# A change to a kernel

A Trainium2 kernel in Tile for eight cores. Each change is traced through the code before it is run; then its result is given, and at the end why.

## The inputs

From the reference program:

~~~python
kernel_name = 'mk_recurrent_d1_jaxref_r8_b316b1'
~~~

The reference program's inputs, by name, type and shape, before any split over the cores:

~~~text
L0_attn_u: bfloat16 [4, 256, 256]
L0_attn_W_in: bfloat16 [1156, 256]
L0_attn_W_conv: bfloat16 [640, 1, 4]
L0_attn_b_conv: bfloat16 [640]
L0_attn_dt_bias: bfloat16 [4]
L0_attn_A_log: bfloat16 [4]
L0_attn_D: bfloat16 [4]
L0_attn_norm_w: bfloat16 [512]
L0_attn_W_out: bfloat16 [256, 512]
L0_ffn_wg: bfloat16 [256, 8]
L0_ffn_fc1_w: bfloat16 [8, 256, 1024]
L0_ffn_fc1_b: bfloat16 [8, 1024]
L0_ffn_fc2_w: bfloat16 [8, 1024, 256]
L0_ffn_fc2_b: bfloat16 [8, 256]
~~~

## The kernel

This version passes the check below. Parts that the changes do not touch are left out, as marked.

~~~python
import numpy as np
import ml_dtypes
import concourse.bass as bass
import concourse.tile as tile
from concourse import mybir
from concourse.libnrt import PhysicalAddress, get_dma_mask_from_physical, logical_to_physical_core_id
BF = mybir.dt.bfloat16
F32 = mybir.dt.float32
ACT = mybir.ActivationFunctionType
ALU = mybir.AluOpType
AX = mybir.AxisListType
ET = mybir.EngineType
GROUPS = [list(range(8))]
def input_shard_spec():
    e8 = ("core_a", "core_b", "hbm")
    return {
        "L0_ffn_fc1_w": (e8, None, None),
        "L0_ffn_fc1_b": (e8, None),
        "L0_ffn_fc2_w": (e8, None, None),
        "L0_ffn_fc2_b": (e8, None),
        "L0_attn_dt_bias": ("hbm",),
        "L0_attn_A_log": ("hbm",),
# ... lines 23 to 25 left out
    }
def route(arm, r):
    chip = arm.logical - arm.logical % 8
    here = logical_to_physical_core_id(arm.logical, arm.node_id_4, trn_type="TRN2")
    there = logical_to_physical_core_id(chip + r, arm.node_id_4, trn_type="TRN2")
    pa = PhysicalAddress.from_phys(there, node_id=arm.node_id_4)
    return dict(pid=pa.pnc, routing_id=pa.rid, dma_engine_mask=get_dma_mask_from_physical(here, there))
def lanes(arm, src, dst):
    chip = arm.logical - arm.logical % 8
    a, b = (logical_to_physical_core_id(chip + r, arm.node_id_4, trn_type="TRN2") for r in (src, dst))
    return get_dma_mask_from_physical(a, b).bit_count()
def kernel(tc, ins, outs):
    nc = tc.nc
    u = ins["L0_attn_u"][:].flatten_outer_dims()
    w_in, w_conv, b_conv = ins["L0_attn_W_in"], ins["L0_attn_W_conv"], ins["L0_attn_b_conv"]
    out = outs[0]
    pt_d = nc.inline_tensor(np.eye(8, dtype=np.float32), name="ptab")
    V, S, G, T = nc.vector, nc.scalar, nc.gpsimd, nc.tensor
    with tc.sbuf_pool(name="sb", bufs=1) as sb, tc.psum_pool(name="ps", bufs=1) as ps:
        def pst(tag, name, shape=(128, 512), dtype=F32):
            return ps.tile(list(shape), dtype, name=name, tag=tag, bufs={"t": 2, "l": 1, "g": 2, "m": 3}[tag])
        def sbt(name, shape, dtype=BF):
            return sb.tile(list(shape), dtype, name=name)
        x = sbt("x", [128, 8, 256])
        ptab = sbt("ptabt", [128, 8], F32)
        xo = sbt("xo", [128, 256])
        wg = sbt("wg", [128, 2, 8])
        winx = sbt("winx", [128, 3, 256])
        winz = sbt("winz", [128, 2, 256])
        wdt = sbt("wdt", [2, 256])
# ... lines 56 to 63 left out
        b1 = sbt("b1", [128, 8])
        b2 = sbt("b2", [128, 256])
        bcv = sbt("bcv", [1, 640])
        ident = sbt("ident", [128, 128])
# ... lines 68 to 82 left out
        bcx = sbt("bcx", [128, 384])
        xr = u.rearrange("(n p) d -> p n d", p=128)
        sy = nc.sync.dma_start
        ysend = [sbt(f"ysend{q}", [128, 8, 128]) for q in range(2)]
        yrecv = [sbt(f"yrecv{q}", [128, 8, 128]) for q in range(2)]
        ssend = sbt("ssend", [128, 260])
        srecv = sbt("srecv", [128, 260])
        full = sbt("full", [128, 8, 256])
        def bc128(ap):
            return ap[:].unsqueeze(0).to_broadcast([128, 2])
        G.memset(b2[:], 0.0)
        with tc.manual_schedule(engines={ET.SP}):
            sy(out=wg[:], in_=ins["L0_ffn_wg"][:, :].rearrange("(k p) e -> p k e", p=128))
            for q in (0, 2):
                sy(out=x[:, 2 * q:2 * q + 2, :], in_=xr[:, 2 * q:2 * q + 2, :])
            sy(out=winx[:, 2, :], in_=w_in[1024:1152, :])
            sy(out=wcv[:], in_=w_conv[:, 0, :].rearrange("(t p) k -> p t k", p=128))
            pid = nc.sync.partition_id()
            par = pid % 2
            sy(out=winx[:, 0:2, :], in_=w_in[bass.ds(par * 256 + 512, 256), :].rearrange("(t p) d -> p t d", p=128))
            sy(out=alog[:], in_=bc128(ins["L0_attn_A_log"]))
            sy(out=dtb[:], in_=bc128(ins["L0_attn_dt_bias"]))
            sy(out=fc1[:], in_=ins["L0_ffn_fc1_w"][0].rearrange("(k p) h -> p k h", p=128))
            sy(out=b1[:], in_=ins["L0_ffn_fc1_b"][0].rearrange("(p m) -> p m", m=8))
            sy(out=bcv[:], in_=b_conv[:].unsqueeze(0))
            sy(out=winz[:], in_=w_in[bass.ds(par * 256, 256), :].rearrange("(t p) d -> p t d", p=128))
            sy(out=nwr[:], in_=ins["L0_attn_norm_w"][:].rearrange("(c p) -> c p", p=128))
            sy(out=wout[:], in_=ins["L0_attn_W_out"][:, :].rearrange("(t p) c -> p t c", p=128))
            sy(out=b2[0:1, :], in_=ins["L0_ffn_fc2_b"][:, :])
            sy(out=fc2[:], in_=ins["L0_ffn_fc2_w"][0].rearrange("(p m) d -> p m d", m=8))
            sy(out=dpar[:], in_=bc128(ins["L0_attn_D"]))
            sy(out=xo[:], in_=u[bass.ds(pid * 128, 128), :])
        ENG = {ET.PE, ET.Activation, ET.DVE, ET.Pool}
        with tc.manual_schedule(engines=ENG):
            for q in (1, 3):
                S.dma_start(out=x[:, 2 * q:2 * q + 2, :], in_=xr[:, 2 * q:2 * q + 2, :])
            S.preload_act_table_set("natural_log_exp_and_others")
            apid = nc.scalar.partition_id()
            apar = apid % 2
            S.dma_start(out=ptab[:], in_=pt_d[bass.ds(apid, 1), :].to_broadcast([128, 8]))
            S.dma_start(out=wdt[:], in_=w_in[bass.ds(apar * 2 + 1152, 2), :])
            V.memset(zero[:], 0.0)
            V.memset(mean_w[:], 1.0 / 256.0)
            V.memset(ones[:], 1.0)
# ... lines 127 to 144 left out
            pp = ppid % 2
            def tri(out_, in_, step, cm, op, fill, n=128):
                G.affine_select(out=out_, in_=in_, pattern=[[step, n]], compare_op=op, fill=fill, base=0, channel_multiplier=cm)
            tri(ident[:], ones[:, 0:128], -1, 1, ALU.is_equal, 0.0)
            G.iota(iota[:], pattern=[[1, 256]], base=-256, channel_multiplier=0, allow_small_or_imprecise_dtypes=True)
            tri(ustr[:], ones[:, 0:128], 1, -1, ALU.is_gt, 0.0)
            tri(lstr[:], ones[:, 0:128], -1, 1, ALU.is_gt, 0.0)
            G.tensor_scalar(out=n256[:], in0=ident[:], scalar1=-256.0, scalar2=None, op0=ALU.mult)
            tri(uif[:], ones[:, 0:128], 1, -1, ALU.is_ge, 0.0)
            t2 = sbt("t2", [128, 2])
            G.tensor_tensor(out=t2[:], in0=ident[:, 0:2], in1=ident[:, 2:4], op=ALU.add)
            G.tensor_tensor(out=t2[:], in0=t2[:], in1=ident[:, 4:6], op=ALU.add)
            sel = sbt("sel", [128, 2, 128])
            G.tensor_copy(out=sel[:], in_=t2[:].unsqueeze(2).to_broadcast([128, 2, 128]))
            G.tensor_scalar(out=maskn[:, 0:128], in0=lstr[:], scalar1=-1e30, scalar2=None, op0=ALU.mult)
            G.tensor_scalar(out=maskn[:, 256:384], in0=lstr[:], scalar1=-1e30, scalar2=None, op0=ALU.mult)
            dz = pst("m", "dz")
            def dummy(n, w=512):
                for _ in range(n):
                    T.matmul(dz[:, 0:w], zero[:, 0:128], zero[:, 0:w], start=True, stop=True)
            dummy(2)
            st = sbt("st", [128, 8, 6], F32)
            xT = sbt("xT", [128, 2, 1024])
            lg_sb = sbt("lgs", [128, 8, 10], F32)
            def x_t(q, e):
                tp = pst("t" if q < 2 else "m", f"xtp{q}", (128, 2, 256), BF)
                for k in range(2):
                    for jj in range(2):
                        T.transpose(tp[:, k, jj * 128:(jj + 1) * 128], x[:, 2 * q + jj, k * 128:(k + 1) * 128], ident[:])
                if e is S:
                    S.copy(out=xT[:, :, q * 256:(q + 1) * 256], in_=tp[:])
                else:
                    V.tensor_copy(out=xT[:, :, q * 256:(q + 1) * 256], in_=tp[:])
            def stats(j):
                V.bn_stats(out=st[:, j, :], in_=x[:, j, :])
            wmp = pst("l", "wmp", (128, 8))
            for k in range(2):
                T.matmul(wmp[:], mean_w[:], wg[:, k, :], start=(k == 0), stop=(k == 1))
            r0 = sbt("r0", [128, 2, 8], F32)
            wgo = sbt("wgo", [128, 2, 3, 8], F32)
            V.tensor_tensor(out=r0[:], in0=wg[:], in1=wmp[:].unsqueeze(1).to_broadcast([128, 2, 8]), op=ALU.subtract)
            V.tensor_copy(out=wgs[:, :, 0, 0:8], in_=r0[:])
            V.tensor_tensor(out=r0[:], in0=r0[:], in1=wgs[:, :, 0, 0:8], op=ALU.subtract)
            V.tensor_copy(out=wgs[:, :, 1, 0:8], in_=r0[:])
            V.tensor_tensor(out=wgs[:, :, 2, 0:8], in0=r0[:], in1=wgs[:, :, 1, 0:8], op=ALU.subtract)
            x_t(0, S)
            stats(0)
            stats(1)
            x_t(1, S)
            x_t(2, V)
            V.tensor_tensor(out=wgo[:], in0=wgs[:, :, :, 0:8],
                            in1=ptab[:].unsqueeze(1).unsqueeze(1).to_broadcast([128, 2, 3, 8]), op=ALU.mult)
            x_t(3, S)
            with nc.allow_low_precision("one-hot sum is exact"):
                V.tensor_reduce(out=wgs[:, :, :, 8:9], in_=wgo[:], axis=AX.X, op=ALU.add)
            stats(2)
            stats(3)
            lg = pst("l", "lg", (128, 8, 30))
            def logits(q):
                for j in (2 * q, 2 * q + 1):
                    for k in range(2):
                        T.matmul(lg[:, j, :], xT[:, k, j * 128:(j + 1) * 128], wgs[:, k].rearrange("p t e -> p (t e)"),
                                 start=(k == 0), stop=(k == 1))
            winT = sbt("winT", [128, 2, 640])
            wdT = sbt("wdT", [128, 2, 2])
            wbp = pst("t", "wbp", (128, 2, 386), BF)
            for q in range(4):
                logits(q)
            for k in range(2):
                T.transpose(wbp[:, k, 384:386], wdt[:, k * 128:(k + 1) * 128], ident[0:2, 0:2])
                T.transpose(wbp[:, k, 256:384], winx[:, 2, k * 128:(k + 1) * 128], ident[:])
            dummy(3)
            wdm = pst("m", "wdm", (128, 2))
            ss = sbt("ss", [128, 4], F32)
            sj = sbt("sj", [128, 256])
            for j in range(4, 8):
                S.activation(out=sj[:], in_=x[:, j, :], func=ACT.Square, accum_out=ss[:, j - 4:j - 3])
            S.copy(out=wdT[:], in_=wbp[:, :, 384:386])
            wdr = sbt("wdr", [128, 2, 2], F32)
            wds = sbt("wds", [128, 2, 2, 2])
            wdmS = sbt("wdmS", [128, 2], F32)
            V.tensor_reduce(out=lg_sb[:], in_=lg[:].rearrange("p n (t e) -> p n e t", t=3), axis=AX.X, op=ALU.add)
            gt = sbt("gt", [128, 8, 8])
            V.tensor_tensor(out=gt[:], in0=lg_sb[:, :, 0:8], in1=lg_sb[:, :, 8:9].to_broadcast([128, 8, 8]), op=ALU.is_gt)
            smv = lg_sb[:, 4:8, 9:10]
            V.tensor_scalar(out=st[:, 4:8, 1:2], in0=smv, scalar1=1.0 / 256.0, scalar2=None, op0=ALU.mult)
            mu = sbt("mu", [128, 8, 1], F32)
            df = sbt("df", [128, 8, 1], F32)
# ... lines 233 to 253 left out
            G.tensor_tensor(out=wdr[:], in0=wdT[:], in1=wdmS[:].unsqueeze(1).to_broadcast([128, 2, 2]), op=ALU.subtract)
            G.tensor_copy(out=wds[:, :, 0, :], in_=wdr[:])
            G.tensor_tensor(out=wds[:, :, 1, :], in0=wdr[:], in1=wds[:, :, 0, :], op=ALU.subtract)
            V.tensor_tensor(out=df[:], in0=st[:, :, 1:2], in1=st[:, :, 4:5], op=ALU.subtract)
            V.tensor_tensor(out=m2[:, 0:4], in0=st[:, 0:4, 2:3], in1=st[:, 0:4, 5:6], op=ALU.add)
            V.tensor_tensor(out=m2[:, 4:8, 0], in0=sm2[:], in1=ss[:], op=ALU.add)
            V.scalar_tensor_tensor(out=df[:], in0=df[:], scalar=64.0, in1=df[:], op0=ALU.mult, op1=ALU.mult)
            V.tensor_tensor(out=mu[:], in0=st[:, :, 1:2], in1=st[:, :, 4:5], op=ALU.add)
            posc = sbt("posc", [128, 8], F32)
            V.tensor_reduce(out=posc[:], in_=pos[:].rearrange("p s n -> p n s"), axis=AX.X, op=ALU.min)
            V.tensor_tensor(out=m2[:], in0=m2[:], in1=df[:], op=ALU.add)
            for k in range(2):
                for t in range(2):
                    T.transpose(wbp[:, k, t * 128:(t + 1) * 128], winx[:, t, k * 128:(k + 1) * 128], ident[:])
            dt_p = pst("m", "dt_p", (128, 2, 4))
            for j in range(2):
                for k in range(2):
                    T.matmul(dt_p[:, j, :], xT[:, k, bass.ds(pb * 256 + j * 128, 128)], wds[:, k].rearrange("p t h -> p (t h)"),
                             start=(k == 0), stop=(k == 1))
            S.activation(out=lv[:], in_=m2[:, :, 0], func=ACT.Ln, scale=1.0 / 256.0, bias=epst[:])
            S.activation(out=rs[:], in_=lv[:], func=ACT.Exp, scale=-0.5)
            aug = sbt("aug", [128, 8, 6])
            S.copy(out=aug[:, :, 0], in_=rs[:])
            S.copy(out=winT[:, :, 256:640], in_=wbp[:, :, 0:384])
            wcx = sbt("wcx", [128, 3, 4])
            S.copy(out=wcx[:, 2, :], in_=wcv[:, 4, :])
            S.copy(out=wcx[:, 0:2, :], in_=wcv[:, bass.ds(apar * 2, 2), :])
            S.copy(out=bcx[0:1, 0:256], in_=bcv[:, bass.ds(apar * 256, 256)])
            S.copy(out=bcx[0:1, 256:384], in_=bcv[:, 512:640])
            aexp = sbt("aexp", [128, 2], F32)
            S.activation(out=aexp[:], in_=alog[:], func=ACT.Exp)
            P = sbt("P", [128, 8, 256])
            def onehot(e, j):
                e.tensor_scalar(out=P[:, j, :], in0=iota[:], scalar1=posc[:, j:j + 1], scalar2=None, op0=ALU.is_equal)
            dps = [pst("g", f"dp{i}", (128, 256)) for i in range(2)]
            PT = sbt("PT", [128, 2, 1024])
            ptp = [pst("t" if i == 0 else "m", f"ptp{i}", (128, 1024), BF) for i in range(2)]
            def p_t(j):
                for i in range(2):
                    T.transpose(ptp[i][:, j * 128:(j + 1) * 128], P[:, j, i * 128:(i + 1) * 128], ident[:])
            def disp(j):
                for i in range(2):
                    T.matmul(dps[i][:], P[:, j, i * 128:(i + 1) * 128], x[:, j, :], start=(j == 0), stop=(j == 7))
# ... lines 297 to 305 left out
            onehot(V, 3)
            V.tensor_tensor(out=aug[:, :, 1], in0=rs[:], in1=aug[:, :, 0], op=ALU.subtract)
            V.tensor_copy(out=aug[:, :, 2], in_=nmr[:])
            onehot(V, 4)
            V.tensor_tensor(out=aug[:, :, 3], in0=nmr[:], in1=aug[:, :, 2], op=ALU.subtract)
            onehot(V, 5)
            onehot(V, 6)
            V.tensor_reduce(out=m1[:], in_=lg_sb[:, :, 0:8], axis=AX.X, op=ALU.max)
            V.tensor_reduce(out=v22(dv0), in_=dt_p[:].rearrange("p j (t h) -> p j h t", t=2), axis=AX.X, op=ALU.add)
            V.tensor_tensor(out=qd[:], in0=lg_sb[:, :, 0:9], in1=m1[:].unsqueeze(2).to_broadcast([128, 8, 9]), op=ALU.subtract)
            V.tensor_tensor(out=v22(dv), in0=v22(dv0), in1=rs[:, bass.ds(vb * 2, 2)].unsqueeze(2).to_broadcast([128, 2, 2]), op=ALU.mult)
            V.tensor_tensor(out=qd[:], in0=qd[:], in1=rs[:].unsqueeze(2).to_broadcast([128, 8, 9]), op=ALU.mult)
            V.tensor_tensor(out=v22(dv), in0=v22(dv), in1=dtb[:].unsqueeze(1).to_broadcast([128, 2, 2]), op=ALU.add)
            V.scalar_tensor_tensor(out=da[:], in0=dv[:], scalar=-1.0, in1=dv[:], op0=ALU.mult, op1=ALU.min)
            for j in range(6):
                disp(j)
            sl_p = pst("l", "sl_p", (128, 2, 4))
            for i in range(2):
                for jj in range(8):
                    T.matmul(sl_p[:, i, :], P[:, jj, i * 128:(i + 1) * 128], aug[:, jj, 0:4], start=(jj == 0), stop=(jj == 7))
            disp(6)
            disp(7)
            sl = sbt("sl", [128, 4], F32)
            ex = sbt("ex", [128, 8, 9], F32)
            S.activation(out=de[:], in_=da[:], func=ACT.Exp)
            dn = sbt("dn", [128, 2, 256])
            V.tensor_scalar(out=du[:], in0=de[:], scalar1=1.0, scalar2=None, op0=ALU.add)
            V.tensor_reduce(out=sl[:], in_=sl_p[:].rearrange("p i (a t) -> p (i a) t", t=2), axis=AX.X, op=ALU.add)
            V.tensor_scalar(out=dn[:, 0, :], in0=dps[0][:], scalar1=sl[:, 0:1], scalar2=sl[:, 1:2], op0=ALU.mult, op1=ALU.add)
            S.activation(out=ex[:], in_=qd[:], func=ACT.Exp)
            S.activation(out=dl[:], in_=du[:], func=ACT.Ln)
            S.activation(out=dn[:, 1, :], in_=dps[1][:], func=ACT.Identity, scale=sl[:, 2:3], bias=sl[:, 3:4])
            S.preload_act_table_set("gelu_and_others")
            for j in range(5):
                p_t(j)
            dT = sbt("dT", [128, 2, 256])
            dtp = pst("t", "dtp", (128, 2, 256), BF)
            for i in range(2):
                for k in range(2):
                    T.transpose(dtp[:, k, i * 128:(i + 1) * 128], dn[:, i, k * 128:(k + 1) * 128], ident[:])
            xnm = sbt("xnm", [128, 2, 256])
            def own_norm(j):
                V.tensor_scalar(out=xnm[:, j, :], in0=x[:, bass.ds(vb * 2 + j, 1), :].rearrange("p a f -> p (a f)"),
                                scalar1=rs[:, bass.ds(vb * 2 + j, 1)], scalar2=nmr[:, bass.ds(vb * 2 + j, 1)],
                                op0=ALU.mult, op1=ALU.add)
            own_norm(0)
            V.tensor_copy(out=dT[:], in_=dtp[:])
            own_norm(1)
            b1f = sbt("b1f", [128, 8], F32)
            G.tensor_copy(out=b1f[:], in_=b1[:])
            diag = sbt("diag", [128, 12, 128])
            def mk_diag(t0, t1):
                n = (t1 - t0) * 4
                G.tensor_tensor(out=diag[:, t0 * 4:t1 * 4], in0=ident[:].unsqueeze(1).to_broadcast([128, n, 128]),
                                in1=wcx[:, t0:t1].rearrange("p t k -> p (t k)").unsqueeze(2).to_broadcast([128, n, 128]), op=ALU.mult)
            mk_diag(2, 3)
            mk_diag(0, 2)
            G.memset(full[:], 0.0)
            mtp = pst("m", "mtp", (128, 2, 2, 128), BF)
            zs = sbt("zs", [128, 2, 256])
            zt = sbt("zt", [128, 2, 256])
            wzp = pst("m", "wzp", (128, 2, 256), BF)
            xmT = sbt("xmT", [128, 2, 256])
            def mamba_t():
                for j in range(2):
                    for k in range(2):
                        T.transpose(mtp[:, k, j, :], xnm[:, j, k * 128:(k + 1) * 128], ident[:])
                for k in range(2):
                    for t in range(2):
                        T.transpose(wzp[:, k, t * 128:(t + 1) * 128], winz[:, t, k * 128:(k + 1) * 128], ident[:])
            def softplus():
                V.tensor_scalar(out=dd[:], in0=du[:], scalar1=-1.0, scalar2=1e-30, op0=ALU.add, op1=ALU.add)
                V.tensor_copy(out=PT[:, 0, :], in_=ptp[0][:])
                V.reciprocal(out=dr[:], in_=dd[:])
                V.tensor_copy(out=xmT[:], in_=mtp[:].rearrange("p k j l -> p k (j l)"))
                V.tensor_copy(out=PT[:, 1, :], in_=ptp[1][:])
                V.tensor_tensor(out=dr[:], in0=dr[:], in1=de[:], op=ALU.mult)
                V.tensor_copy(out=winT[:, :, 0:256], in_=wzp[:])
                V.scalar_tensor_tensor(out=dq[:], in0=dl[:], scalar=1e-30, in1=dr[:], op0=ALU.add, op1=ALU.mult)
                V.scalar_tensor_tensor(out=dt[:], in0=dv[:], scalar=0.0, in1=dq[:], op0=ALU.max, op1=ALU.add)
                V.scalar_tensor_tensor(out=adt[:], in0=v22(dt), scalar=-1.0,
                                       in1=aexp[:].unsqueeze(1).to_broadcast([128, 2, 2]), op0=ALU.mult, op1=ALU.mult)
            adt = sbt("adt", [128, 2, 2], F32)
            def proj(ts):
                xp = pst("m", f"xp{ts[0]}", (128, 2, 256))
                for i, t in enumerate(ts):
                    for k in range(2):
                        T.matmul(xp[:, i, :], winT[:, k, 256 + t * 128:384 + t * 128], xmT[:, k, :], start=(k == 0), stop=(k == 1))
                V.tensor_copy(out=xpre[:, ts[0]:ts[0] + len(ts), 4:260], in_=xp[:, 0:len(ts), :])
# ... lines 395 to 397 left out
            hT = sbt("hT", [128, 8, 256])
            def ffn1(mm):
                hp = pst("g", f"hp{mm}", (128, 2, 256))
                for i in range(2):
                    m = mm * 2 + i
                    for k in range(2):
                        T.matmul(hp[:, i, :], fc1[:, k, m:1024:8], dT[:, k, :], start=(k == 0), stop=(k == 1))
                for i in range(2):
                    m = mm * 2 + i
                    S.activation(out=hT[:, m, :], in_=hp[:, i, :], func=ACT.Gelu, bias=b1f[:, m:m + 1])
            ffn1(0)
            for j in range(5, 8):
                p_t(j)
            ffn1(1)
            mamba_t()
            softplus()
            ffn1(2)
            ffn1(3)
            proj((2,))
            proj((0, 1))
            ads = sbt("ads", [128, 2, 3, 2])
            ar = sbt("ar", [128, 2, 2], F32)
            G.tensor_copy(out=ads[:, :, 0, :], in_=adt[:])
            G.tensor_tensor(out=ar[:], in0=adt[:], in1=ads[:, :, 0, :], op=ALU.subtract)
            G.tensor_copy(out=ads[:, :, 1, :], in_=ar[:])
            G.tensor_tensor(out=ads[:, :, 2, :], in0=ar[:], in1=ads[:, :, 1, :], op=ALU.subtract)
            e8 = sbt("e8", [128, 8, 8], F32)
            for j in range(8):
                V.max(out=e8[:, j, :], in_=ex[:, j, 0:8])
            z8 = sbt("z8", [128, 8], F32)
            V.tensor_reduce(out=z8[:], in_=ex[:, :, 0:8], axis=AX.X, op=ALU.add)
            p1 = sbt("p1", [128, 8], F32)
            gs = sbt("gs", [128, 8], F32)
            ga = sbt("ga", [128, 8], F32)
            cown = sbt("cown", [128, 2, 2], F32)
            nwc = sbt("nwc", [128, 2], F32)
            zp = pst("m", "zp", (128, 2, 256))
            for t in range(2):
                for k in range(2):
                    T.matmul(zp[:, t, :], winT[:, k, t * 128:(t + 1) * 128], xmT[:, k, :], start=(k == 0), stop=(k == 1))
            nw_p = pst("t", "nw_p", (128, 2), BF)
            T.transpose(nw_p[:], nwr[:], ident[0:2, 0:2])
            wop = pst("t", "wop", (128, 2, 256), BF)
            for c in range(2):
                for t in range(2):
                    T.transpose(wop[:, c, t * 128:(t + 1) * 128], wout[:, t, c * 128:(c + 1) * 128], ident[:])
            cc_p = pst("l", "cc_p", (128, 2, 3, 2))
            av = lambda j: ads[:, j].rearrange("p t h -> p (t h)")
            T.matmul(cc_p[:, 0].rearrange("p t h -> p (t h)"), uif[:], av(0), start=True, stop=True)
            T.matmul(cc_p[:, 1].rearrange("p t h -> p (t h)"), uif[:], av(1), start=True, stop=False)
            T.matmul(cc_p[:, 1].rearrange("p t h -> p (t h)"), ones[:, 0:128], av(0), start=False, stop=True)
            V.reciprocal(out=p1[:], in_=z8[:])
            V.tensor_tensor(out=gs[:], in0=e8[:, :, 0], in1=e8[:, :, 1], op=ALU.add)
            V.tensor_scalar(out=nwc[:], in0=nw_p[:], scalar1=128.0 ** 0.5, scalar2=None, op0=ALU.mult)
            V.tensor_tensor(out=gs[:], in0=gs[:], in1=p1[:], op=ALU.mult)
            V.tensor_tensor(out=ga[:], in0=ex[:, :, 8], in1=p1[:], op=ALU.mult)
            V.tensor_reduce(out=cown[:], in_=cc_p[:].rearrange("p j t h -> p j h t"), axis=AX.X, op=ALU.add)
            V.tensor_scalar(out=gs[:], in0=gs[:], scalar1=1e-9, scalar2=None, op0=ALU.max)
            S.activation(out=zt[:], in_=zp[:], func=ACT.Tanh, scale=0.5)
            V.reciprocal(out=gs[:], in_=gs[:])
            V.scalar_tensor_tensor(out=zs[:], in0=zt[:], scalar=1.0, in1=zp[:], op0=ALU.add, op1=ALU.mult)
            V.tensor_tensor(out=ga[:], in0=ga[:], in1=gs[:], op=ALU.mult)
            csv = csb[:, :, 0:6].rearrange("p j (t h) -> p j t h", t=3)
            cr1 = sbt("cr1", [128, 2, 2], F32)
            bias = sbt("bias", [128, 2, 2], F32)
            G.tensor_copy(out=csv[:, :, 0, :], in_=cown[:])
            G.tensor_tensor(out=cr1[:], in0=cown[:], in1=csv[:, :, 0, :], op=ALU.subtract)
            G.tensor_copy(out=csv[:, :, 1, :], in_=cr1[:])
            G.tensor_tensor(out=csv[:, :, 2, :], in0=cr1[:], in1=csv[:, :, 1, :], op=ALU.subtract)
            G.tensor_scalar(out=bias[:], in0=cown[:], scalar1=-1.0, scalar2=None, op0=ALU.mult)
            dph = sbt("dph", [128, 2], F32)
            G.tensor_scalar(out=dph[:], in0=dpar[:], scalar1=0.5, scalar2=None, op0=ALU.mult)
            dI = sbt("dI", [128, 2, 128])
            G.tensor_tensor(out=dI[:], in0=ident[:].unsqueeze(1).to_broadcast([128, 2, 128]),
                            in1=dph[:].unsqueeze(2).to_broadcast([128, 2, 128]), op=ALU.mult)
            bcp = pst("m", "bcp", (128, 256))
            for k in range(4):
                T.matmul(bcp[:], diag[:, 8 + k, :], xpre[:, 2, 1 + k:257 + k], start=(k == 0), stop=False)
            T.matmul(bcp[:], bcx[:, 256:384], ones[:], start=False, stop=True)
            cp = pst("m", "cp", (128, 2, 256))
            for t in range(2):
                for k in range(4):
                    T.matmul(cp[:, t, :], diag[:, t * 4 + k, :], xpre[:, t, 1 + k:257 + k], start=(k == 0), stop=False)
                T.matmul(cp[:, t, :], bcx[:, t * 128:(t + 1) * 128], ones[:], start=False, stop=True)
            S.activation(out=th[:, 2, :], in_=bcp[:], func=ACT.Tanh, scale=0.5)
            V.tensor_copy(out=aug[:, :, 4], in_=ga[:])
            V.tensor_tensor(out=aug[:, :, 5], in0=ga[:], in1=aug[:, :, 4], op=ALU.subtract)
            for i in range(2):
                V.scalar_tensor_tensor(out=bc[:, i, :], in0=th[i * 64:(i + 1) * 64, 2, :], scalar=1.0, in1=bcp[i * 64:(i + 1) * 64, :],
                                       op0=ALU.add, op1=ALU.mult)
            woT = sbt("woT", [128, 2, 256])
            for c in range(2):
# ... lines 490 to 493 left out
            for i in range(2):
                for j in range(8):
                    T.matmul(gc_p[:, i, :], P[:, j, i * 128:(i + 1) * 128], aug[:, j, 4:6], start=(j == 0), stop=(j == 7))
            ct_p = pst("t", "ct_p", (128, 2, 128), BF)
            for j in range(2):
                T.transpose(ct_p[:, j, :], csb[:, j], ident[:])
# ... lines 500 to 504 left out
            eo = sbt("eo", [128, 2, 256])
            def ffn2(i):
                ep = pst("g", f"ep{i}", (128, 256))
                T.matmul(ep[:], ones[:, 0:128], b2[:], start=True, stop=False)
                for m in range(8):
                    T.matmul(ep[:], hT[:, m, i * 128:(i + 1) * 128], fc2[:, m, :], start=False, stop=(m == 7))
                if i == 0:
                    V.tensor_scalar(out=eo[:, i, :], in0=ep[:], scalar1=gc[:, i:i + 1], scalar2=None, op0=ALU.mult)
                else:
                    S.activation(out=eo[:, i, :], in_=ep[:], func=ACT.Copy, scale=gc[:, i:i + 1])
# ... lines 515 to 520 left out
            E = sbt("E", [128, 2, 384])
# ... lines 522 to 532 left out
            xtk = sbt("xtk", [128, 4, 128])
            V.tensor_tensor(out=xtk[:], in0=xkp[:], in1=dt[:].unsqueeze(2).to_broadcast([128, 4, 128]), op=ALU.mult)
            ffn2(1)
            MT = sbt("MT", [128, 2, 384])
# ... lines 537 to 539 left out
            for h in range(2):
                T.matmul(y_p[:, h, :], dI[:, h, :], xc[:, h, :], start=True, stop=False)
                T.matmul(y_p[:, h, :], xtk[:, h, :], MT[:, h, 0:256], start=False, stop=False)
                T.matmul(y_p[:, h, 128:256], xtk[:, 2 + h, :], MT[:, h, 256:384], start=False, stop=True)
            gT = sbt("gT", [128, 2, 256])
            V.tensor_tensor(out=gT[:], in0=y_p[:], in1=zs[:], op=ALU.mult)
            def scatter(q):
                ev = [(0, 4, "g", S), (4, 6, "g", S), (6, 8, "t", V)]
                for a, b, tag, e in ev:
                    yp = pst(tag, f"yp{q}{a}", (128, b - a, 128))
                    for j in range(a, b):
                        for c in range(2):
                            T.matmul(yp[:, j - a, :], PT[:, c, j * 128:(j + 1) * 128], eo[:, c, q * 128:(q + 1) * 128],
                                     start=(c == 0), stop=(c == 1))
                    if e is V:
                        V.tensor_copy(out=ysend[q][:, a:b, :], in_=yp[:])
                    else:
                        S.copy(out=ysend[q][:, a:b, :], in_=yp[:])
            gsq = sbt("gsq", [128, 2, 256])
            scatter(0)
            V.tensor_tensor(out=gsq[:], in0=gT[:], in1=gT[:], op=ALU.mult)
            so_p = pst("m", "so_p", (128, 256))
            mo_p = pst("t", "mo_p", (128, 1))
            for c in range(2):
                T.matmul(so_p[:], gT[:, c, bass.ds((1 - pp) * 128, 128)], woT[:, c, :], start=(c == 0), stop=(c == 1))
            S.copy(out=ssend[:, 0:256], in_=so_p[:])
            scatter(1)
            for c in range(2):
                T.matmul(mo_p[:], gsq[:, c, bass.ds((1 - pp) * 128, 128)], ones[:, 0:1], start=(c == 0), stop=(c == 1))
            V.memset(ssend[:, 258:260], 0.0)
            V.tensor_copy(out=ssend[:, 256:257], in_=mo_p[:])
            V.tensor_tensor(out=ssend[:, 257:258], in0=mo_p[:], in1=ssend[:, 256:257], op=ALU.subtract)
        with tc.collective(replica_groups=GROUPS, shared_outs=[yrecv[0][:], yrecv[1][:], srecv[:]], sems=4, stream="a") as cc:
            ya, yb, pair, done = cc.sems
            n = cc.remote_dma_broadcast_einops(yrecv[0][:], ysend[0][:], remote_sem=ya, rearrange="R p S f -> S p R f")
            for arm in tc.SwitchCoreId([ET.Pool]):
# ... lines 576 to 624 left out
~~~

## The check

Each version is built for the chip and then run in the instruction-level simulator with its race detector on. The run must end, and the outputs must be finite and agree with the reference within bounds. A version can fail by a data race, a semaphore race, a deadlock, NaN or inf, wrong values, a read of memory that it has not written, or a refusal by the build. The simulator fills memory that was never written with NaN and refuses most reads of bytes that still belong to an earlier tile. Tile gives a tile its slot at its first write; tiles of one tag take their slots in the order in which the code first writes them, while other ready work may be reordered; a deadlock over slots is found when the kernel is built. The race detector takes semaphore waits and drains, with what follows from them, as order. Queue order serves between TensorE's matmuls and transposes, except in the row-tile case below; on another engine it does not order a compute instruction's write after an earlier compute instruction's read, whatever the distance. It also counts as data races, when nothing orders them, two engines on one PSUM bank and 32-partition quadrant, reads included; two matmuls from different row tiles of one tiling mode into one bank and quadrant; and two Pool instructions in which different Q7 cores both read or both write the same 16 partitions, the cores being counted from each operand's start partition. A wait on an engine's compute instruction covers its earlier compute instructions. Most reads of SBUF or PSUM bytes last written under another tensor's name are refused, padding included.

## Change 1, to the kernel above

~~~diff
--- before.py
+++ after.py
@@ -92,13 +92,14 @@
             return ap[:].unsqueeze(0).to_broadcast([128, 2])
         G.memset(b2[:], 0.0)
         with tc.manual_schedule(engines={ET.SP}):
-            sy(out=wg[:], in_=ins["L0_ffn_wg"][:, :].rearrange("(k p) e -> p k e", p=128))
-            for q in (0, 2):
+            for q in range(4):
                 sy(out=x[:, 2 * q:2 * q + 2, :], in_=xr[:, 2 * q:2 * q + 2, :])
+            pid = nc.sync.partition_id()
+            sy(out=ptab[:], in_=pt_d[bass.ds(pid, 1), :].to_broadcast([128, 8]))
+            par = pid % 2
+            sy(out=wdt[:], in_=w_in[bass.ds(par * 2 + 1152, 2), :])
             sy(out=winx[:, 2, :], in_=w_in[1024:1152, :])
             sy(out=wcv[:], in_=w_conv[:, 0, :].rearrange("(t p) k -> p t k", p=128))
-            pid = nc.sync.partition_id()
-            par = pid % 2
             sy(out=winx[:, 0:2, :], in_=w_in[bass.ds(par * 256 + 512, 256), :].rearrange("(t p) d -> p t d", p=128))
             sy(out=alog[:], in_=bc128(ins["L0_attn_A_log"]))
             sy(out=dtb[:], in_=bc128(ins["L0_attn_dt_bias"]))
@@ -114,13 +115,10 @@
             sy(out=xo[:], in_=u[bass.ds(pid * 128, 128), :])
         ENG = {ET.PE, ET.Activation, ET.DVE, ET.Pool}
         with tc.manual_schedule(engines=ENG):
-            for q in (1, 3):
-                S.dma_start(out=x[:, 2 * q:2 * q + 2, :], in_=xr[:, 2 * q:2 * q + 2, :])
             S.preload_act_table_set("natural_log_exp_and_others")
+            S.dma_start(out=wg[:], in_=ins["L0_ffn_wg"][:, :].rearrange("(k p) e -> p k e", p=128))
             apid = nc.scalar.partition_id()
             apar = apid % 2
-            S.dma_start(out=ptab[:], in_=pt_d[bass.ds(apid, 1), :].to_broadcast([128, 8]))
-            S.dma_start(out=wdt[:], in_=w_in[bass.ds(apar * 2 + 1152, 2), :])
             V.memset(zero[:], 0.0)
             V.memset(mean_w[:], 1.0 / 256.0)
             V.memset(ones[:], 1.0)
@@ -158,6 +156,8 @@
             G.tensor_copy(out=sel[:], in_=t2[:].unsqueeze(2).to_broadcast([128, 2, 128]))
             G.tensor_scalar(out=maskn[:, 0:128], in0=lstr[:], scalar1=-1e30, scalar2=None, op0=ALU.mult)
             G.tensor_scalar(out=maskn[:, 256:384], in0=lstr[:], scalar1=-1e30, scalar2=None, op0=ALU.mult)
+            notme = sbt("notme", [128, 8], F32)
+            G.tensor_scalar(out=notme[:], in0=ptab[:], scalar1=-1.0, scalar2=1.0, op0=ALU.mult, op1=ALU.add)
             dz = pst("m", "dz")
             def dummy(n, w=512):
                 for _ in range(n):
@@ -177,19 +177,19 @@
                     V.tensor_copy(out=xT[:, :, q * 256:(q + 1) * 256], in_=tp[:])
             def stats(j):
                 V.bn_stats(out=st[:, j, :], in_=x[:, j, :])
+            x_t(0, S)
             wmp = pst("l", "wmp", (128, 8))
             for k in range(2):
                 T.matmul(wmp[:], mean_w[:], wg[:, k, :], start=(k == 0), stop=(k == 1))
             r0 = sbt("r0", [128, 2, 8], F32)
             wgo = sbt("wgo", [128, 2, 3, 8], F32)
+            stats(0)
+            stats(1)
             V.tensor_tensor(out=r0[:], in0=wg[:], in1=wmp[:].unsqueeze(1).to_broadcast([128, 2, 8]), op=ALU.subtract)
             V.tensor_copy(out=wgs[:, :, 0, 0:8], in_=r0[:])
             V.tensor_tensor(out=r0[:], in0=r0[:], in1=wgs[:, :, 0, 0:8], op=ALU.subtract)
             V.tensor_copy(out=wgs[:, :, 1, 0:8], in_=r0[:])
             V.tensor_tensor(out=wgs[:, :, 2, 0:8], in0=r0[:], in1=wgs[:, :, 1, 0:8], op=ALU.subtract)
-            x_t(0, S)
-            stats(0)
-            stats(1)
             x_t(1, S)
             x_t(2, V)
             V.tensor_tensor(out=wgo[:], in0=wgs[:, :, :, 0:8],
@@ -199,6 +199,7 @@
                 V.tensor_reduce(out=wgs[:, :, :, 8:9], in_=wgo[:], axis=AX.X, op=ALU.add)
             stats(2)
             stats(3)
+            dummy(1, 256)
             lg = pst("l", "lg", (128, 8, 30))
             def logits(q):
                 for j in (2 * q, 2 * q + 1):
@@ -213,7 +214,7 @@
             for k in range(2):
                 T.transpose(wbp[:, k, 384:386], wdt[:, k * 128:(k + 1) * 128], ident[0:2, 0:2])
                 T.transpose(wbp[:, k, 256:384], winx[:, 2, k * 128:(k + 1) * 128], ident[:])
-            dummy(3)
+            dummy(4)
             wdm = pst("m", "wdm", (128, 2))
             ss = sbt("ss", [128, 4], F32)
             sj = sbt("sj", [128, 256])
@@ -266,10 +267,6 @@
                 for t in range(2):
                     T.transpose(wbp[:, k, t * 128:(t + 1) * 128], winx[:, t, k * 128:(k + 1) * 128], ident[:])
             dt_p = pst("m", "dt_p", (128, 2, 4))
-            for j in range(2):
-                for k in range(2):
-                    T.matmul(dt_p[:, j, :], xT[:, k, bass.ds(pb * 256 + j * 128, 128)], wds[:, k].rearrange("p t h -> p (t h)"),
-                             start=(k == 0), stop=(k == 1))
             S.activation(out=lv[:], in_=m2[:, :, 0], func=ACT.Ln, scale=1.0 / 256.0, bias=epst[:])
             S.activation(out=rs[:], in_=lv[:], func=ACT.Exp, scale=-0.5)
             aug = sbt("aug", [128, 8, 6])
@@ -287,7 +284,6 @@
                 e.tensor_scalar(out=P[:, j, :], in0=iota[:], scalar1=posc[:, j:j + 1], scalar2=None, op0=ALU.is_equal)
             dps = [pst("g", f"dp{i}", (128, 256)) for i in range(2)]
             PT = sbt("PT", [128, 2, 1024])
-            ptp = [pst("t" if i == 0 else "m", f"ptp{i}", (128, 1024), BF) for i in range(2)]
             def p_t(j):
                 for i in range(2):
                     T.transpose(ptp[i][:, j * 128:(j + 1) * 128], P[:, j, i * 128:(i + 1) * 128], ident[:])
@@ -310,6 +306,14 @@
             V.tensor_tensor(out=aug[:, :, 3], in0=nmr[:], in1=aug[:, :, 2], op=ALU.subtract)
             onehot(V, 5)
             onehot(V, 6)
+            for j in range(4):
+                disp(j)
+            for j in range(2):
+                for k in range(2):
+                    T.matmul(dt_p[:, j, :], xT[:, k, bass.ds(pb * 256 + j * 128, 128)], wds[:, k].rearrange("p t h -> p (t h)"),
+                             start=(k == 0), stop=(k == 1))
+            disp(4)
+            disp(5)
             V.tensor_reduce(out=m1[:], in_=lg_sb[:, :, 0:8], axis=AX.X, op=ALU.max)
             V.tensor_reduce(out=v22(dv0), in_=dt_p[:].rearrange("p j (t h) -> p j h t", t=2), axis=AX.X, op=ALU.add)
             V.tensor_tensor(out=qd[:], in0=lg_sb[:, :, 0:9], in1=m1[:].unsqueeze(2).to_broadcast([128, 8, 9]), op=ALU.subtract)
@@ -317,8 +321,6 @@
             V.tensor_tensor(out=qd[:], in0=qd[:], in1=rs[:].unsqueeze(2).to_broadcast([128, 8, 9]), op=ALU.mult)
             V.tensor_tensor(out=v22(dv), in0=v22(dv), in1=dtb[:].unsqueeze(1).to_broadcast([128, 2, 2]), op=ALU.add)
             V.scalar_tensor_tensor(out=da[:], in0=dv[:], scalar=-1.0, in1=dv[:], op0=ALU.mult, op1=ALU.min)
-            for j in range(6):
-                disp(j)
             sl_p = pst("l", "sl_p", (128, 2, 4))
             for i in range(2):
                 for jj in range(8):
@@ -336,6 +338,7 @@
             S.activation(out=dl[:], in_=du[:], func=ACT.Ln)
             S.activation(out=dn[:, 1, :], in_=dps[1][:], func=ACT.Identity, scale=sl[:, 2:3], bias=sl[:, 3:4])
             S.preload_act_table_set("gelu_and_others")
+            ptp = [pst("t" if i == 0 else "l", f"ptp{i}", (128, 1024), BF) for i in range(2)]
             for j in range(5):
                 p_t(j)
             dT = sbt("dT", [128, 2, 256])
@@ -343,6 +346,21 @@
             for i in range(2):
                 for k in range(2):
                     T.transpose(dtp[:, k, i * 128:(i + 1) * 128], dn[:, i, k * 128:(k + 1) * 128], ident[:])
+            b1f = sbt("b1f", [128, 8], F32)
+            G.tensor_copy(out=b1f[:], in_=b1[:])
+            diag = sbt("diag", [128, 12, 128])
+            def mk_diag(t0, t1):
+                n = (t1 - t0) * 4
+                G.tensor_tensor(out=diag[:, t0 * 4:t1 * 4], in0=ident[:].unsqueeze(1).to_broadcast([128, n, 128]),
+                                in1=wcx[:, t0:t1].rearrange("p t k -> p (t k)").unsqueeze(2).to_broadcast([128, n, 128]), op=ALU.mult)
+            mk_diag(2, 3)
+            oth = sbt("oth", [128, 8, 8], F32)
+            om = sbt("om", [128, 8], F32)
+            z8 = sbt("z8", [128, 8], F32)
+            gs = sbt("gs", [128, 8], F32)
+            ga = sbt("ga", [128, 8], F32)
+            G.tensor_tensor(out=oth[:], in0=ex[:, :, 0:8], in1=notme[:].unsqueeze(1).to_broadcast([128, 8, 8]), op=ALU.mult)
+            mk_diag(0, 2)
             xnm = sbt("xnm", [128, 2, 256])
             def own_norm(j):
                 V.tensor_scalar(out=xnm[:, j, :], in0=x[:, bass.ds(vb * 2 + j, 1), :].rearrange("p a f -> p (a f)"),
@@ -351,15 +369,14 @@
             own_norm(0)
             V.tensor_copy(out=dT[:], in_=dtp[:])
             own_norm(1)
-            b1f = sbt("b1f", [128, 8], F32)
-            G.tensor_copy(out=b1f[:], in_=b1[:])
-            diag = sbt("diag", [128, 12, 128])
-            def mk_diag(t0, t1):
-                n = (t1 - t0) * 4
-                G.tensor_tensor(out=diag[:, t0 * 4:t1 * 4], in0=ident[:].unsqueeze(1).to_broadcast([128, n, 128]),
-                                in1=wcx[:, t0:t1].rearrange("p t k -> p (t k)").unsqueeze(2).to_broadcast([128, n, 128]), op=ALU.mult)
-            mk_diag(2, 3)
-            mk_diag(0, 2)
+            V.tensor_reduce(out=z8[:], in_=ex[:, :, 0:8], axis=AX.X, op=ALU.add)
+            V.tensor_reduce(out=om[:], in_=oth[:], axis=AX.X, op=ALU.max)
+            V.tensor_tensor(out=gs[:], in0=ex[:, :, 8], in1=om[:], op=ALU.add)
+            V.scalar_tensor_tensor(out=gs[:], in0=z8[:], scalar=1e-9, in1=gs[:], op0=ALU.mult, op1=ALU.max)
+            V.reciprocal(out=gs[:], in_=gs[:])
+            V.tensor_tensor(out=ga[:], in0=ex[:, :, 8], in1=gs[:], op=ALU.mult)
+            G.tensor_copy(out=aug[:, :, 4], in_=ga[:])
+            G.tensor_tensor(out=aug[:, :, 5], in0=ga[:], in1=aug[:, :, 4], op=ALU.subtract)
             G.memset(full[:], 0.0)
             mtp = pst("m", "mtp", (128, 2, 2, 128), BF)
             zs = sbt("zs", [128, 2, 256])
@@ -378,7 +395,6 @@
                 V.tensor_copy(out=PT[:, 0, :], in_=ptp[0][:])
                 V.reciprocal(out=dr[:], in_=dd[:])
                 V.tensor_copy(out=xmT[:], in_=mtp[:].rearrange("p k j l -> p k (j l)"))
-                V.tensor_copy(out=PT[:, 1, :], in_=ptp[1][:])
                 V.tensor_tensor(out=dr[:], in0=dr[:], in1=de[:], op=ALU.mult)
                 V.tensor_copy(out=winT[:, :, 0:256], in_=wzp[:])
                 V.scalar_tensor_tensor(out=dq[:], in0=dl[:], scalar=1e-30, in1=dr[:], op0=ALU.add, op1=ALU.mult)
@@ -411,6 +427,7 @@
             ffn1(1)
             mamba_t()
             softplus()
+            S.copy(out=PT[:, 1, :], in_=ptp[1][:])
             ffn1(2)
             ffn1(3)
             proj((2,))
@@ -421,14 +438,6 @@
             G.tensor_tensor(out=ar[:], in0=adt[:], in1=ads[:, :, 0, :], op=ALU.subtract)
             G.tensor_copy(out=ads[:, :, 1, :], in_=ar[:])
             G.tensor_tensor(out=ads[:, :, 2, :], in0=ar[:], in1=ads[:, :, 1, :], op=ALU.subtract)
-            e8 = sbt("e8", [128, 8, 8], F32)
-            for j in range(8):
-                V.max(out=e8[:, j, :], in_=ex[:, j, 0:8])
-            z8 = sbt("z8", [128, 8], F32)
-            V.tensor_reduce(out=z8[:], in_=ex[:, :, 0:8], axis=AX.X, op=ALU.add)
-            p1 = sbt("p1", [128, 8], F32)
-            gs = sbt("gs", [128, 8], F32)
-            ga = sbt("ga", [128, 8], F32)
             cown = sbt("cown", [128, 2, 2], F32)
             nwc = sbt("nwc", [128, 2], F32)
             zp = pst("m", "zp", (128, 2, 256))
@@ -446,17 +455,10 @@
             T.matmul(cc_p[:, 0].rearrange("p t h -> p (t h)"), uif[:], av(0), start=True, stop=True)
             T.matmul(cc_p[:, 1].rearrange("p t h -> p (t h)"), uif[:], av(1), start=True, stop=False)
             T.matmul(cc_p[:, 1].rearrange("p t h -> p (t h)"), ones[:, 0:128], av(0), start=False, stop=True)
-            V.reciprocal(out=p1[:], in_=z8[:])
-            V.tensor_tensor(out=gs[:], in0=e8[:, :, 0], in1=e8[:, :, 1], op=ALU.add)
             V.tensor_scalar(out=nwc[:], in0=nw_p[:], scalar1=128.0 ** 0.5, scalar2=None, op0=ALU.mult)
-            V.tensor_tensor(out=gs[:], in0=gs[:], in1=p1[:], op=ALU.mult)
-            V.tensor_tensor(out=ga[:], in0=ex[:, :, 8], in1=p1[:], op=ALU.mult)
             V.tensor_reduce(out=cown[:], in_=cc_p[:].rearrange("p j t h -> p j h t"), axis=AX.X, op=ALU.add)
-            V.tensor_scalar(out=gs[:], in0=gs[:], scalar1=1e-9, scalar2=None, op0=ALU.max)
             S.activation(out=zt[:], in_=zp[:], func=ACT.Tanh, scale=0.5)
-            V.reciprocal(out=gs[:], in_=gs[:])
             V.scalar_tensor_tensor(out=zs[:], in0=zt[:], scalar=1.0, in1=zp[:], op0=ALU.add, op1=ALU.mult)
-            V.tensor_tensor(out=ga[:], in0=ga[:], in1=gs[:], op=ALU.mult)
             csv = csb[:, :, 0:6].rearrange("p j (t h) -> p j t h", t=3)
             cr1 = sbt("cr1", [128, 2, 2], F32)
             bias = sbt("bias", [128, 2, 2], F32)
@@ -480,8 +482,6 @@
                     T.matmul(cp[:, t, :], diag[:, t * 4 + k, :], xpre[:, t, 1 + k:257 + k], start=(k == 0), stop=False)
                 T.matmul(cp[:, t, :], bcx[:, t * 128:(t + 1) * 128], ones[:], start=False, stop=True)
             S.activation(out=th[:, 2, :], in_=bcp[:], func=ACT.Tanh, scale=0.5)
-            V.tensor_copy(out=aug[:, :, 4], in_=ga[:])
-            V.tensor_tensor(out=aug[:, :, 5], in0=ga[:], in1=aug[:, :, 4], op=ALU.subtract)
             for i in range(2):
                 V.scalar_tensor_tensor(out=bc[:, i, :], in0=th[i * 64:(i + 1) * 64, 2, :], scalar=1.0, in1=bcp[i * 64:(i + 1) * 64, :],
                                        op0=ALU.add, op1=ALU.mult)
@@ -543,6 +543,10 @@
                 T.matmul(y_p[:, h, 128:256], xtk[:, 2 + h, :], MT[:, h, 256:384], start=False, stop=True)
             gT = sbt("gT", [128, 2, 256])
             V.tensor_tensor(out=gT[:], in0=y_p[:], in1=zs[:], op=ALU.mult)
+            gsq = sbt("gsq", [128, 2, 256])
+            so_p = pst("m", "so_p", (128, 256))
+            mo_p = pst("t", "mo_p", (128, 1))
+            V.tensor_tensor(out=gsq[:], in0=gT[:], in1=gT[:], op=ALU.mult)
             def scatter(q):
                 ev = [(0, 4, "g", S), (4, 6, "g", S), (6, 8, "t", V)]
                 for a, b, tag, e in ev:
@@ -555,20 +559,16 @@
                         V.tensor_copy(out=ysend[q][:, a:b, :], in_=yp[:])
                     else:
                         S.copy(out=ysend[q][:, a:b, :], in_=yp[:])
-            gsq = sbt("gsq", [128, 2, 256])
             scatter(0)
-            V.tensor_tensor(out=gsq[:], in0=gT[:], in1=gT[:], op=ALU.mult)
-            so_p = pst("m", "so_p", (128, 256))
-            mo_p = pst("t", "mo_p", (128, 1))
             for c in range(2):
                 T.matmul(so_p[:], gT[:, c, bass.ds((1 - pp) * 128, 128)], woT[:, c, :], start=(c == 0), stop=(c == 1))
             S.copy(out=ssend[:, 0:256], in_=so_p[:])
-            scatter(1)
             for c in range(2):
                 T.matmul(mo_p[:], gsq[:, c, bass.ds((1 - pp) * 128, 128)], ones[:, 0:1], start=(c == 0), stop=(c == 1))
             V.memset(ssend[:, 258:260], 0.0)
             V.tensor_copy(out=ssend[:, 256:257], in_=mo_p[:])
             V.tensor_tensor(out=ssend[:, 257:258], in0=mo_p[:], in1=ssend[:, 256:257], op=ALU.subtract)
+            scatter(1)
         with tc.collective(replica_groups=GROUPS, shared_outs=[yrecv[0][:], yrecv[1][:], srecv[:]], sems=4, stream="a") as cc:
             ya, yb, pair, done = cc.sems
             n = cc.remote_dma_broadcast_einops(yrecv[0][:], ysend[0][:], remote_sem=ya, rearrange="R p S f -> S p R f")
~~~

### Trace

1. Hunks in order.
- SP block: all four `x` loads on SP, plus `ptab` and `wdt`; `pid`/`par` move up; `wg` leaves.
- ENG head: the ScalarE `x`, `ptab`, `wdt` loads go; `wg` is loaded there.
- Pool: new `notme` [128,8] F32 from `ptab`.
- `x_t(0, S)` moves before `wmp`; `stats(0)`, `stats(1)` move before `r0`.
- `dummy(1, 256)` is added before `lg`; `dummy(3)` becomes `dummy(4)` (`dz`, tag m).
- The `dt_p` matmuls (tag m) move after `disp(3)`; `disp(0..5)` move before the `m1` reduce.
- `ptp` moves down; `ptp1` goes from tag m to tag l.
- `b1f`, `diag`, `mk_diag` move before `own_norm`; new `oth`, `om`; `z8`, `gs`, `ga` move up.
- New gate arithmetic; `aug` columns 4 and 5 move from VectorE to Pool.
- The `PT[:, 1, :]` copy moves from VectorE to ScalarE, after `softplus()`.
- `e8`, `p1` and the old gate lines go.
- `gsq`, `so_p`, `mo_p` are declared earlier; `scatter(1)` moves last.

2. Loads. `for q in range(4)` gives x[:, 0:2], 2:4, 4:6, 6:8: all eight row blocks once. `pid = nc.sync.partition_id()` stands before `bass.ds(pid, 1)` and `bass.ds(par * 2 + 1152, 2)`, and each index is formed on the engine issuing the load. `apar` remains for `wcv[:, bass.ds(apar * 2, 2), :]`. Readers of `ptab`, `wdt`, `wg` and `x` all come later in code than the loads, so Tile gives each a wait on the DMA. The Trainium skill's DMA page says completion is not FIFO per issuing engine; is queue order relied on anywhere? No: every destination is disjoint, and consumers wait on completion.

3. `notme = ptab * -1 + 1`. `ptab` is a row of `np.eye(8)` broadcast to 128 partitions, so `notme` is 0 at the own expert and 1 elsewhere. Operands are SBUF, which Pool may reach, and all start at partition 0, so core k handles the same 16 partitions throughout.

4. Front of the PE queue: x_t(0), wmp, x_t(1), x_t(2), x_t(3), dummy, lg. Tag l has one slot: wmp, then lg. lg's first write waits for the `r0` subtract that reads wmp. On VectorE that subtract stands after stats(0) and stats(1), which need only `x`. Tag t: xtp0, xtp1, then wbp, which waits for a ScalarE evacuation. Tag m: dz, xtp2, xtp3; wdm waits for an evacuated xtp. Does the extra `dummy` prolong dz? Its last printed use is still the dummy call before `wdm`, and dz already had its slot, so no new wait appears. The width 256 lies inside `zero[:, 0:512]`, already read by default-width dummies.

5. `dt_p`. Writers: four matmuls, after disp(0..3). The only printed reader is the `v22(dv0)` reduce, still later in code than the matmuls. Its operand `wds` is finished by Pool much earlier. disp groups 0 and 1 are open in the two g banks meanwhile: could `start=True` in dt_p clear their bits? The PSUM page confines that clearing to the bank holding the output; dt_p is in an m bank and `dps` are in g banks. Within dt_p, j=0 stops before j=1 starts, and they use columns 0-3 and 4-7. Lines 297 to 305 are left out; nothing printed suggests a dt_p read there.

6. disp order: j = 0, 1, 2, 3, 4, 5, then sl_p, 6, 7. start at j=0, stop at j=7, each once. PE waits for P[:, j], made by one-hots that do not wait on disp. No cycle.

7. `ptp1` on tag l. Order of first writes up to cc_p: wmp, lg, pos, sl_p, ptp1, cc_p. Trip p_t(0) on PE waits for VectorE's `sl` reduce, which needs sl_p matmuls already earlier on PE. `p_t` runs for j = 0..4 and then 5..7, every column of 1024 once, and all calls follow the new `ptp` line. Size: 1024 bf16 = 2048 bytes, one bank. Release: `S.copy(out=PT[:, 1, :], in_=ptp[1][:])`. On ScalarE this follows the gelus of ffn1(0) and ffn1(1), both of which precede it on PE. Could PE block before feeding it? p_t(5..7) stand between ffn1(0) and ffn1(1) and need no new slot. After it come hp2 and hp3, each waiting for older gelus on g. cc_p on l then waits for that copy, which depends on nothing after p_t(7) and ffn1(1). The slot chain closes. Lines 395 to 397, before the ffn1 calls, are left out; no printed line shows a tag l tile there.

8. Tags t and m afterwards. ptp0 takes a t slot, and dtp the one freed by `winT[:, :, 256:640]`. nw_p and wop wait for the PT0 copy and the dT copy, both earlier on VectorE. Tag m loses ptp1, so mtp, wzp and xp meet less pressure. A ScalarE copy reading bf16 PSUM into SBUF is legal: PSUM reads are allowed at any dtype. PT1's first reader is `scatter(0)`.

9. Gate values. oth is ex with the own column zeroed; om is the best other; gs = own + om. For a token that keeps the own expert in its top two, the two largest are exactly own and best other, so gs equals e8[0]+e8[1]. Old: (own/z) / max(sum/z, 1e-9). New: own / max(z·1e-9, sum). These are equal algebraically. What of a token outside the top two? Its ga differs, but its P row should be zero: `gt` counts greater logits, and `posc` feeds the `is_equal` one-hot. The intermediate position lines are left out, though dispatch itself depends on that. ga stays finite, since the largest ex is about 1 and so gs is positive: either own is the maximum or om is.

10. New cross-engine chain: ScalarE writes `ex`; Pool does b1f, mk_diag(2,3), oth; VectorE does own_norm(0), dT, own_norm(1), z8, om (waits for oth), gs, ga; Pool then does aug 4 and aug 5. Is there a cycle? Pool's mk_diag(0,2) between needs only ident and wcx. VectorE needs nothing from Pool's aug lines. dtp, which VectorE awaits for dT, needs dn, made before. `gs` is read and written in place elementwise. The chain ends at the `aug[:, j, 4:6]` matmuls, well after. Both aug columns have all 8 positions written, and sl_p reads columns 0:4, which are disjoint. The second Pool instruction reads aug 4 on the same cores that wrote it.

11. Removed names: printed uses of `e8` and `p1` are gone with their definitions. `z8`, `gs`, `ga` are defined before use.

12. Tail. PE order: scatter(0) (yp00, yp04 on g, yp06 on t), so_p, mo_p on t, scatter(1). VectorE order: gsq, yp06 copy, memset, two mo_p reads, yp16 copy. yp16's slot waits at most for the yp06 copy or the mo_p reads, all earlier on VectorE than its own copy. gsq is written before mo_p's matmuls in code. ScalarE: two copies, the so_p copy, two copies, in PE order. The early `pst` calls cost nothing, since slots go at first write. Tiles live at the same time occupy different banks, and a tile in a reused slot waits for the earlier tile's evacuation, so evacuations do not collide with PE writes into other tiles.

13. Space: e8 (256 bytes) and p1 (32) go; oth (256), om and notme (32 each) come. Growth is 32 bytes per partition.

14. Weighing. No fault was followed to a failure. The riskiest new access is the ScalarE read of `ptp[1]` on the single l slot between sl_p and cc_p; it closes through `V.tensor_reduce(out=sl[:]...)` before it, and the `S.copy` of PT1 ahead of cc_p's first matmul. What remains open is the left-out lines. The forecast is that the version passes.

Verdict before the run: it passes the check (chance of passing: 87 in 100).

### Result

The version passed the check.

## Why change 1 passed

A near version read memory that it had not written, or went out of bounds:

~~~text
concourse.bass_interp.WorkerFailure: Worker process crashed during simulation: 1 (exit code 1), 2 (exit code 1), 3 (exit code 1), 4 (exit code 1), 5 (exit code 1), 6 (exit code 1), 7 (exit code 1), 8 (exit code 1)
Worker 1 raised RuntimeError: Attempt to read data for psum tensor dt_p_337 (id: 11) accessed memory that's potentially conflicting with
- xtp3_248 (line 46, id: 6)
(The other workers' errors are in this exception's `raised`, and on stderr.)
~~~

From that version to this one:

~~~diff
--- before.py
+++ after.py
@@ -307,11 +307,4 @@
             onehot(V, 5)
             onehot(V, 6)
-            V.tensor_reduce(out=m1[:], in_=lg_sb[:, :, 0:8], axis=AX.X, op=ALU.max)
-            V.tensor_reduce(out=v22(dv0), in_=dt_p[:].rearrange("p j (t h) -> p j h t", t=2), axis=AX.X, op=ALU.add)
-            V.tensor_tensor(out=qd[:], in0=lg_sb[:, :, 0:9], in1=m1[:].unsqueeze(2).to_broadcast([128, 8, 9]), op=ALU.subtract)
-            V.tensor_tensor(out=v22(dv), in0=v22(dv0), in1=rs[:, bass.ds(vb * 2, 2)].unsqueeze(2).to_broadcast([128, 2, 2]), op=ALU.mult)
-            V.tensor_tensor(out=qd[:], in0=qd[:], in1=rs[:].unsqueeze(2).to_broadcast([128, 8, 9]), op=ALU.mult)
-            V.tensor_tensor(out=v22(dv), in0=v22(dv), in1=dtb[:].unsqueeze(1).to_broadcast([128, 2, 2]), op=ALU.add)
-            V.scalar_tensor_tensor(out=da[:], in0=dv[:], scalar=-1.0, in1=dv[:], op0=ALU.mult, op1=ALU.min)
             for j in range(4):
                 disp(j)
@@ -322,4 +315,11 @@
             disp(4)
             disp(5)
+            V.tensor_reduce(out=m1[:], in_=lg_sb[:, :, 0:8], axis=AX.X, op=ALU.max)
+            V.tensor_reduce(out=v22(dv0), in_=dt_p[:].rearrange("p j (t h) -> p j h t", t=2), axis=AX.X, op=ALU.add)
+            V.tensor_tensor(out=qd[:], in0=lg_sb[:, :, 0:9], in1=m1[:].unsqueeze(2).to_broadcast([128, 8, 9]), op=ALU.subtract)
+            V.tensor_tensor(out=v22(dv), in0=v22(dv0), in1=rs[:, bass.ds(vb * 2, 2)].unsqueeze(2).to_broadcast([128, 2, 2]), op=ALU.mult)
+            V.tensor_tensor(out=qd[:], in0=qd[:], in1=rs[:].unsqueeze(2).to_broadcast([128, 8, 9]), op=ALU.mult)
+            V.tensor_tensor(out=v22(dv), in0=v22(dv), in1=dtb[:].unsqueeze(1).to_broadcast([128, 2, 2]), op=ALU.add)
+            V.scalar_tensor_tensor(out=da[:], in0=dv[:], scalar=-1.0, in1=dv[:], op0=ALU.mult, op1=ALU.min)
             sl_p = pst("l", "sl_p", (128, 2, 4))
             for i in range(2):
~~~

The change most easily breaks where the `dt_p` matmuls move down past `disp(3)`. `dt_p` is a tile of tag m, and Tile gives it its slot only at its first write, so its one printed reader, the reduce `V.tensor_reduce(out=v22(dv0), in_=dt_p[:]...)`, must stand after those matmuls in the code. In this version it does: the four matmuls, then `disp(4)`, `disp(5)`, then the `m1` reduce and the `dv0` reduce. Tile then records a read after a write and makes VectorE wait for TensorE.

The near version differs only in the place of seven VectorE lines. There they stood before `disp(0)` and the moved matmuls, so the `dv0` reduce read a tile not yet written. The message says so: the read of `dt_p_337` hit memory "potentially conflicting with" `xtp3_248`, an earlier tile of tag m whose bytes the slot still held.

The rule comes from the check's text (slot at first write; bytes of an earlier tile may not be read) and from the message.

The other moved tile, `ptp1` on tag l, holds because `S.copy(out=PT[:, 1, :], in_=ptp[1][:])` precedes the first `cc_p` matmul in the code, and the gelus ahead of that copy need only matmuls issued earlier and `b1f`, which Pool makes without waiting for `ptp1`.

On a chip. No chip run of this version is shown, and a pass in the simulator leaves that open.

The trace in hindsight. Step 5 decided it: "still later in code than the matmuls" is exactly what the near version lacks. Step 7 closes the tag l chain.

Step 9 holds in "since the largest ex is about 1": nine columns are exponentiated after subtracting the maximum of the eight, and the ninth repeats the own expert's logit, so the largest is 1 up to rounding and `gs` is positive. Step 4's list of the PE queue leaves out `dummy(2)`, which stands ahead of `x_t(0, S)`; its account of the slots already counts `dz` first, so nothing else in it changes.

Steps 5, 7 and 9 leaned on left-out lines (297 to 305, 395 to 397, the position lines). The pass settles those doubts for the simulator: no unseen early read of `dt_p`, no other tag l tile in the way, and outputs within bounds with the new gate.

To carry over. When a change moves the matmuls that first write a pooled PSUM tile, check that every reader of that tile still comes after them in code order; before its first write the tile has no slot, and the read can meet an earlier tile's bytes.
